# A change to a kernel

A Trainium2 kernel in raw Bass. Each change is traced through the code before it is run; then its result is given, and at the end why.

## The inputs

From the reference program:

~~~python
kernel_name = 'mk_adj_preln_d1_adj_512_c38185'
_drawn_inputs = setup_inputs
def setup_inputs(seed: int = 0):
    np.random.seed(seed)
    _w = jnp.asarray
    def _rec_inputs():
        import jax
        import jax.numpy as jnp
        _gk = jax.random.key(seed)
        x = -0.0005963 + 1.001 * jax.random.normal(jax.random.fold_in(_gk, 1), (6144, 512), jnp.float32)
        _w = (1.0 + jnp.arange(6144, dtype=jnp.float32)) ** -0.5
        _w = _w / _w.mean()
        _pij = jnp.clip(0.000651042 * _w[:, None] * _w[None, :], 0.0, 1.0)
        _a = jax.random.uniform(jax.random.fold_in(_gk, 2), (6144, 6144)) < _pij
        adj = _a.astype(jnp.int32)
        return x, adj
    x, adj = _rec_inputs()
    def _L0_gnn_setup():
        import jax, jax.numpy as jnp
        import numpy as np
        N = 6144
        IN_FEATS = 512
        OUT_FEATS = 64
        NHEADS = 8
        ALPHA = 0.2
        NEG_BIG = -9000000000000000.0
        key = jax.random.key(seed)
        k_x, k_adj, k_w, k_a1, k_a2 = jax.random.split(key, 5)
        x = jax.random.normal(k_x, (N, IN_FEATS), dtype=jnp.float32)
        adj = jax.random.randint(k_adj, (N, N), 0, 2, dtype=jnp.int32)
        gain = 1.414
        bw = gain * np.sqrt(6.0 / (IN_FEATS + OUT_FEATS))
        W = jax.random.uniform(k_w, (NHEADS, IN_FEATS, OUT_FEATS), jnp.float32, -bw, bw)
        ba = gain * np.sqrt(6.0 / (OUT_FEATS + 1))
        a1 = jax.random.uniform(k_a1, (NHEADS, OUT_FEATS), jnp.float32, -ba, ba)
        a2 = jax.random.uniform(k_a2, (NHEADS, OUT_FEATS), jnp.float32, -ba, ba)
        return {'x': x, 'adj': adj, 'W': W, 'a1': a1, 'a2': a2}
    _L0_gnn_all = _L0_gnn_setup()
    _L0_gnn_in = {k: v for k, v in _L0_gnn_all.items() if k in ('W', 'a1', 'a2', )}
    del _L0_gnn_all
    return {
        "x": x,
        "adj": adj,
        "L0_gnn_W": _L0_gnn_in["W"],
        "L0_gnn_a1": _L0_gnn_in["a1"],
        "L0_gnn_a2": _L0_gnn_in["a2"],
    }
def setup_inputs(seed=0):
    import zlib
    import numpy as np
    out = dict(_drawn_inputs(seed))
    spreads = {}
    factors = {}
    for name, (base, spread) in spreads.items():
        noise = np.random.default_rng([zlib.crc32(name.encode()), seed]).standard_normal(out[name].shape)
        drawn = base * np.exp(spread * noise) if base else spread * noise
        out[name] = jnp.asarray(drawn.astype(out[name].dtype))
    for name, factor in factors.items():
        out[name] = (out[name] * factor).astype(out[name].dtype)
    return out
~~~

## The kernel

This version passes the check below. Parts that the changes do not touch are left out, as marked.

~~~python
import concourse.bass as bass
from concourse import mybir
from contextlib import ExitStack
F32 = mybir.dt.float32
BF16 = mybir.dt.bfloat16
I32 = mybir.dt.int32
ALU = mybir.AluOpType
ACT = mybir.ActivationFunctionType
AX = mybir.AxisListType
P = 128
N = 6144
D = 512
H = 8
F = 64
HF = H * F
TILES = N // P
# ... lines 17 to 23 left out
INFO = 2 + 2 * H
GROUP = 1024
GROUPS = N // GROUP
XB = 6
EARLY = 30
HALF = N // 2
# ... lines 30 to 35 stand in the diff
    marks = sorted(marks)
    kept = [0]
    for m in marks[1:]:
        if m - kept[-1] >= narrowest:
            kept.append(m)
    return list(zip(kept[:-1], kept[1:]))
def even_shares(shares):
    marks = [max(8 * PACK * (k > 0), N * k * k // (shares * shares)) for k in range(shares + 1)]
# ... lines 44 to 46 left out
        self.tile, self.lo, self.hi, self.slots = tile, lo, hi, slots
        self.direct, self.rest = blocks
        self.segments = [s for s in segments if lo <= s[0] < hi]
        self.kind, self.place, self.first, self.last = kind, place, first, last
# ... lines 51 to 55 left out
def make_visits():
# ... lines 57 to 61 left out
    half = even_shares(16)
# ... lines 63 to 71 left out
VISITS = make_visits()
V = len(VISITS)
SLOTS = {"A": 40, "B": 24, "C": 16}
# ... lines 75 to 77 left out
LAYOUTS = {1: even_shares(16), 2: even_shares(8), 12: even_shares(4)}
# ... lines 79 to 85 left out
        self.parts, self.group, self.tile, self.kind, self.slots = parts, group, v.tile, v.kind, v.slots
        self.direct, self.rest, self.first, self.last = v.direct, v.rest, v.first, v.last
# ... lines 88 to 90 left out
        self.directs, self.rests = self.n * v.direct, self.n * v.rest
# ... lines 92 to 104 left out
UNITS = make_units()
U = len(UNITS)
GROUPED = [u for u in UNITS if u.last]
BLOCKS = max(u.blocks for u in UNITS)
# ... lines 109 to 124 left out
def segments_of(t):
    return [(lo // PACK, hi // PACK) for lo, hi in LAYOUTS[layout_of(t)]]
def buffer_of(i):
    return i % 6 if i < 2 * EARLY else (i - 2 * EARLY) % 3
def occupant(i):
    return max((k for k in range(i) if buffer_of(k) == buffer_of(i)), default=None)
def adj_landed(i):
    return 16 * sum(buffer_of(k) == buffer_of(i) for k in range(i + 1))
def steps_of(t):
    return sum(2 * (v.slots // 8) - 1 for v in VISITS if v.tile == t)
def cut_count(t):
    return sum(steps_of(s) for s in range(1, t))
# ... lines 137 to 142 left out
def load_adj(sp, sb, adj, i):
    u, t = buffer_of(i), i // 2
    if occupant(i) is not None:
        sp.wait_ge(sb["checked"], occupant(i) + 1)
        if occupant(i) < 2:
            sp.wait_ge(sb["keyed"], 1)
    sp.dma_start(sb["adj_rows"][u][:], adj[t * P:(t + 1) * P, i % 2 * HALF:(i % 2 + 1) * HALF]).then_inc(sb["adj_loaded"][u], 16)
def pack(nc, act, sb, t, half):
    i = 2 * t + half
    act.wait_ge(sb["adj_loaded"][buffer_of(i)], adj_landed(i))
    if t >= 3:
        act.wait_ge(sb["searched"], t - 2)
    if i:
        act.wait_ge(sb["checked"], i)
# ... lines 157 to 162 stand in the diff
    if n == 0 and t >= 3:
        dve.wait_ge(sb["cands_ready"], t - 2)
    ins = nc.vector.max(sb["best"][:, t % 2, 8 * n:8 * n + 8], sb["packed"][:, t % 2, lo:hi])
    if n == len(segments_of(t)) - 1:
        ins.then_inc(sb["best_found"], 1)
def search(nc, dve, sb, t, n):
    lo, hi = segments_of(t)[n]
# ... lines 170 to 172 left out
    ins = nc.vector.max_index(sb["places"][:, t % 2, 8 * n:8 * n + 8], sb["best"][:, t % 2, 8 * n:8 * n + 8], sb["packed"][:, t % 2, lo:hi])
    if n == len(segments_of(t)) - 1:
        ins.then_inc(sb["searched"], 1)
def rank(nc, dve, sb, t, n):
    cut = cut_count(t)
    for v in (v for v in VISITS if v.tile == t):
# ... lines 179 to 182 left out
        first = 8 * PACK * next(s for s, seg in enumerate(LAYOUTS[layout_of(t)]) if seg[0] == v.lo)
        part = sb["cands"][:, t % 2, first:first + 8 * PACK * len(v.segments)]
        best = sb["info" + v.kind][:, v.place, 8 * (n // 2):8 * (n // 2) + 8]
        if n:
            dve.wait_ge(sb["cut_step"], cut + n)
# ... lines 188 to 199 left out
def rise(nc, dve, sb, t):
# ... lines 201 to 203 left out
    for v, first, segments in shares_of(t):
        places = sb["places"][:, t % 2, 8 * first:8 * (first + segments)].unsqueeze(1).to_broadcast([P, PACK, 8 * segments])
        ins = nc.vector.scalar_tensor_tensor(by_byte(sb["risen"], first, segments), places, float(PACK),
                                             by_byte(sb["bases"][layout_of(t)], first, segments), ALU.mult, ALU.add)
    ins.then_inc(sb["rose"], 1)
def candidates(nc, dve, sb, t):
# ... lines 210 to 212 left out
    for v, first, segments in shares_of(t):
        found = sb["best"][:, t % 2, 8 * first:8 * (first + segments)].bitcast(mybir.dt.uint8).rearrange("p (w b) -> p b w", b=PACK)
        ins = nc.vector.scalar_tensor_tensor(by_byte(sb["cands"][:, t % 2], first, segments), found, 81.0,
                                             by_byte(sb["risen"], first, segments), ALU.is_equal, ALU.mult)
    ins.then_inc(sb["cands_ready"], 1)
def scan_step(nc, dve, sb, t, n, first):
    segments = len(segments_of(t))
    if n < segments:
        greatest(nc, dve, sb, t, n)
        if t > first and n == 0:
            rise(nc, dve, sb, t - 1)
        if t > first and n == 1:
            candidates(nc, dve, sb, t - 1)
        return
    search(nc, dve, sb, t, n - segments)
    if t > first:
        steps, n = steps_of(t - 1), n - segments
        for m in range(steps * n // segments, steps * (n + 1) // segments):
            rank(nc, dve, sb, t - 1, m)
def rank_last(nc, dve, sb, t):
    rise(nc, dve, sb, t)
    candidates(nc, dve, sb, t)
    for n in range(steps_of(t)):
        rank(nc, dve, sb, t, n)
def spread_over(costs, rounds):
    whole, done, rounds_of = sum(costs), 0.0, []
    for c in costs:
        rounds_of.append(min(rounds - 1, int((done + c / 2) / whole * rounds)))
        done += c
    return rounds_of
def scan_cost(t, n):
    segments = segments_of(t)
    lo, hi = segments[n % len(segments)]
    return 0.3 + 0.00107 * (hi - lo)
def setup(nc, sb, x, adj, W, a1, a2):
    with ExitStack() as ctx:
# ... lines 249 to 251 left out
        product_done, folded = (ctx.enter_context(nc.semaphore(n)) for n in ("product_done", "folded"))
        block = ctx.enter_context(nc.Block())
        @block.sync
        def _(sp):
            sp.dma_start(sb["x_rows"][:, 0], x[0:P]).then_inc(sb["x_loaded"][0], 16)
            sp.dma_start(a_rows[:, 0], broadcast_rows(a1)).then_inc(a_loaded, 16)
            sp.dma_start(a_rows[:, 1], broadcast_rows(a2)).then_inc(a_loaded, 16)
            for kc in range(KC):
                sp.dma_start(sb["W"][:, kc, :].rearrange("p (h f) -> p h f", h=H),
                             W[:, kc * P:(kc + 1) * P, :].rearrange("h p f -> p h f")).then_inc(w_loaded, 16)
            for u in range(1, 3):
                sp.dma_start(sb["x_rows"][:, u], x[u * P:(u + 1) * P]).then_inc(sb["x_loaded"][u], 16)
            load_adj(sp, sb, adj, 0)
            load_adj(sp, sb, adj, 1)
            for u in range(3, XB):
                sp.dma_start(sb["x_rows"][:, u], x[u * P:(u + 1) * P]).then_inc(sb["x_loaded"][u], 16)
            for i in range(2, 6):
                load_adj(sp, sb, adj, i)
        @block.gpsimd
        def _(pool):
            nc.gpsimd.memset(sb["ones"][:], 1.0).then_inc(ones_set, 1)
            pool.wait_ge(ones_set, 1)
            nc.gpsimd.affine_select(out=sb["ident"][:], in_=sb["ones"][:], compare_op=ALU.is_equal, fill=0.0,
                                    base=0, pattern=[[-1, P]], channel_multiplier=1)
            nc.gpsimd.iota(sb["digits"][:], [[1, N]], base=1, channel_multiplier=0, allow_small_or_imprecise_dtypes=True)
            for t, segments in LAYOUTS.items():
                for _, first, count in shares_of(t):
                    for b in range(PACK):
# ... lines 280 to 285 stand in the diff
                dve.wait_ge(product_done, kc + 1)
                nc.vector.tensor_reduce(sb["Wa"][:, kc, :], product[:, kc % 2].rearrange("p a h f -> p (a h) f"),
                                        AX.X, ALU.add).then_inc(folded, 1)
            dve.wait_ge(a_loaded, 32)
            for kc in range(KC):
                dve.wait_ge(w_loaded, 16 * KC)
                if kc >= 2:
                    dve.wait_ge(folded, kc - 1)
                nc.vector.tensor_tensor(product[:, kc % 2], sb["W"][:, kc, :].rearrange("p (h f) -> p h f", h=H)
                                        .unsqueeze(1).to_broadcast([P, 2, H, F]), a_rows[:], ALU.mult).then_inc(product_done, 1)
                if kc >= 1:
                    fold(kc - 1)
            fold(KC - 1)
def count_early(nc, dve, sb, crowd_done, shares, filled, counted):
    E, n = EARLY_VISITS, [0]
    used = {kind: sb["used" + kind] for kind, _, _ in EARLY_KINDS}
    degree, listed, empty, rising, in_slots, in_rows = (sb[name] for name in ("degree", "listed", "empty", "rising_col", "in_slots", "in_rows"))
    def did(ins):
        n[0] += 1
        ins.then_inc(counted, 1)
# ... lines 306 to 308 left out
    dve.wait_ge(sb["cut_step"], cut_count(EARLY))
    dve.wait_ge(sb["checked"], 2 * EARLY)
    for kind, v0, v1 in EARLY_KINDS:
        did(nc.vector.tensor_scalar(used[kind][:], sb["info" + kind][:, 0:v1 - v0, 0:SLOTS[kind]], 0.0, None, ALU.is_gt))
    did(nc.vector.tensor_reduce(in_rows[:], sb["sums"][:, 0:EARLY], AX.X, ALU.add))
# ... lines 314 to 334 left out
def project_and_scan(nc, sb, x, adj, table, out):
# ... lines 336 to 338 left out
    dve_items = [("key", g, 1.15) for g in range(GROUPS)]
# ... lines 340 to 343 left out
    dve_round = spread_over([c for _, _, c in dve_items], TILES)
    rounds_of = {t: [r for (kind, what, _), r in zip(dve_items, dve_round) if kind == "scan" and what[0] == t] for t in range(1, EARLY)}
    rounds_of[0] = [r for (kind, _, _), r in zip(dve_items, dve_round) if kind == "key"]
    scanned_in = {t: r[-1] for t, r in rounds_of.items()}
    act_items = [(t, half) for t in range(EARLY) for half in range(2)]
    act_round = [max(0, rounds_of[t][0] - 1) for t, half in act_items]
    assert all(act_round[2 * t] >= scanned_in[t - 2] for t in range(2, EARLY))
    with ExitStack() as ctx:
        def buf(name, shape, dtype=F32):
            return ctx.enter_context(nc.sbuf_tensor(name, shape, dtype))
        def psum(name, shape):
            return ctx.enter_context(nc.psum_tensor(name, shape, F32))
        def sem(name):
            return ctx.enter_context(nc.semaphore(name))
        stats = buf("stats", [P, TILES, 6])
        both, gap = buf("both", [P, TILES, 3]), buf("gap", [P, TILES, 3])
# ... lines 360 to 362 left out
        keys = buf("keys", [P, N])
        crowd = buf("crowd", [P, 2, SEGMENTS * 8])
        found = buf("found", [P, 2, SLOTS["A"]])
# ... lines 366 to 373 left out
        block = ctx.enter_context(nc.Block())
        @block.sync
        def _(sp):
            for t in range(TILES):
                if t >= 1:
                    sp.wait_ge(h_copied, t)
                    sp.dma_start(table[(t - 1) * P + 1:t * P + 1], h_rows[:, (t - 1) % HB]).then_inc(stored[(t - 1) % HB], 16)
                if t + XB < TILES:
                    sp.wait_ge(norm_done, t + 1)
                    sp.dma_start(x_rows[:, t % XB], x[(t + XB) * P:(t + XB + 1) * P]).then_inc(x_loaded[t % XB], 16)
                for i in range(6, 2 * EARLY + 3):
                    if act_round[occupant(i)] == t:
                        load_adj(sp, sb, adj, i)
                if t % 2 == 0 and 1 <= t // 2 <= len(COPIED):
                    copy_nodes(sp, sb, x, out, COPIED[t // 2 - 1])
            sp.wait_ge(h_copied, TILES)
            sp.dma_start(table[(TILES - 1) * P + 1:N + 1], h_rows[:, (TILES - 1) % HB]).then_inc(stored[(TILES - 1) % HB], 16)
            for u in range(HB):
                sp.wait_ge(stored[u], 16 * (TILES // HB))
# ... lines 393 to 406 left out
                ins = nc.vector.scalar_tensor_tensor(keys[:, cols], sb["adj_rows"][half][:, g * GROUP - half * HALF:(g + 1) * GROUP - half * HALF],
                                                     float(STEP), sb["digits"][:, cols], ALU.mult, ALU.add)
# ... lines 409 to 509 left out
                        mm = nc.tensor.transpose(psT[:, t % 2, kc], normed[:, t % 2, kc * P:(kc + 1) * P], sb["ident"][:])
# ... lines 511 to 570 left out
def plan(nc, sb, table):
    E, kinds = EARLY_VISITS, EARLY_KINDS
    with ExitStack() as ctx:
        def buf(name, shape, dtype=F32):
            return ctx.enter_context(nc.sbuf_tensor(name, shape, dtype))
        def sem(name):
            return ctx.enter_context(nc.semaphore(name))
        half, listed, in_slots, in_rows = buf("half", [P, E]), sb["listed"], sb["in_slots"], sb["in_rows"]
        most, hi_lo, ext = buf("most", [P, 2 * H]), buf("hi_lo", [H, 2]), buf("ext", [H, 2 * H])
        bound8, spread = buf("bound8", [P, 2 * H]), buf("spread", [P, H])
        raw, bound, flags = buf("raw", [P, TILES, H]), sb["bound"], sb["flags"]
# ... lines 582 to 584 left out
        psC = ctx.enter_context(nc.psum_tensor("psC2", [P, 512], F32))
        psD = ctx.enter_context(nc.psum_tensor("psD2", [P, 512], F32))
        made, step, summed, stored = sem("made"), sem("step"), sem("summed"), sem("mean_stored")
        most_ready, extremes_ready = sem("most_ready"), sem("extremes_ready")
        mean_ready = sem("mean_ready")
        block = ctx.enter_context(nc.Block())
        @block.gpsimd
        def _(pool):
            nc.gpsimd.memset(mean_row[:, 1], 0.0)
# ... lines 594 to 599 stand in the diff
            def did(ins):
                n[0] += 1
                ins.then_inc(step, 1)
            def settle():
                dve.wait_ge(step, n[0])
            did(nc.vector.tensor_reduce(most[:, 0:H], S2(sb).rearrange("p t h -> p h t"), AX.X, ALU.max))
# ... lines 606 to 612 left out
            did(nc.vector.tensor_scalar(ext[:, 0:H], sb["ident"][0:H, 0:H], hi_lo[:, 0:1], None, ALU.mult))
            did(nc.vector.tensor_scalar(ext[:, H:2 * H], sb["ident"][0:H, 0:H], hi_lo[:, 1:2], None, ALU.mult))
# ... lines 615 to 660 left out
        def _(pe):
            pe.wait_ge(made, 1)
            nc.tensor.matmul(psA[:, 0:E], sb["earlier"][:], listed[:], start=True, stop=True)
            nc.tensor.matmul(psB[:, 0:E], sb["ones"][:], listed[:], start=True, stop=True).then_inc(summed, 1)
            pe.wait_ge(most_ready, 1)
            nc.tensor.transpose(psC[0:H, 0:P], most[:, 0:H], sb["ident"][:])
            nc.tensor.transpose(psC[0:H, P:2 * P], most[:, H:2 * H], sb["ident"][:]).then_inc(summed, 1)
            pe.wait_ge(extremes_ready, 1)
            nc.tensor.matmul(psD[:, 0:2 * H], sb["ones"][0:H, :], ext[:], start=True, stop=True).then_inc(summed, 1)
            nc.tensor.matmul(psC[:, 0:HF], sb["ones"][:], sb["node_sum"][:], start=True, stop=True).then_inc(summed, 1)
        @block.sync
        def _(sp):
            sp.wait_ge(mean_ready, 1)
            sp.dma_start(table[N + 1:N + 2], mean_row[:, 0]).then_inc(stored, 16)
            sp.dma_start(table[0:1], mean_row[:, 1]).then_inc(stored, 16)
            sp.wait_ge(stored, 32)
# ... lines 677 to 689 stand in the diff
        at, places, olds = 0, [], []
        for u, w in enumerate(UNITS):
            at = at if at + w.blocks <= size else 0
            old = [k for k in range(u) if places[k] < at + w.blocks and at < places[k] + UNITS[k].blocks]
            places.append(at)
            olds.append(max(old, default=-1))
            at += w.blocks
        return places, olds
    node_at, node_old = ring(RING)
    with ExitStack() as ctx:
        def buf(name, shape, dtype=F32):
            return ctx.enter_context(nc.sbuf_tensor(name, shape, dtype))
        def psum(name, shape):
            return ctx.enter_context(nc.psum_tensor(name, shape, F32))
        def sem(name):
            return ctx.enter_context(nc.semaphore(name))
# ... lines 706 to 710 left out
        slot = buf("slot", [P, RESTS])
        chosen = buf("chosen", [P, RESTS * 40])
        column = buf("list_column", [P, AHEAD, RESTS], mybir.dt.uint32)
        nodes = buf("nodes", [P, RING, TABLE])
        to_row = buf("to_row", [P, TURNS, RESTS, P])
        score = buf("score", [P, 3, BLOCKS, H])
        recip, agg = buf("recip", [P, 2, H]), buf("agg", [P, 2, 2, HF])
        result = buf("result", [P, 4, 2, HF])
# ... lines 719 to 726 stand in the diff
        squared, owners, looked_up, facts_done = sem("squared"), sem("owners"), sem("looked_up"), sem("facts_done")
        sides_done = sem("sides_done")
        front_step, columns, added_s, leaky, shifted = sem("front_step"), sem("columns"), sem("added_s"), sem("leaky"), sem("shifted")
        turned, weights, weighted, summed = sem("turned"), sem("weights"), sem("weighted"), sem("rows_summed")
        weights_kept = sem("weights_kept")
        below_done, agg_done, grown_done = sem("below_done"), sem("agg_done"), sem("grown_done")
# ... lines 733 to 738 stand in the diff
        def out_written(g):
            return 16 * sum(lies_in_output(v) == lies_in_output(GROUPED[g]) for v in GROUPED[g % 4:g + 1:4])
        owned = [sum(w.n for w in UNITS[:u]) for u in range(U + 1)]
        def landed(u):
            return 16 * sum(w.blocks for w in UNITS[u % AHEAD:u + 1:AHEAD])
        def looked(array, w, more=INFO):
            width = w.slots + more
            return array[:, 0:w.rests * width].rearrange("p (q c) -> p q c", c=width)
# ... lines 747 to 756 left out
        def _(pool):
            nc.gpsimd.iota(edge_no[:], [[1, longest * P]], base=0, channel_multiplier=0, allow_small_or_imprecise_dtypes=True).then_inc(made, 1)
            nc.gpsimd.iota(list_no[:], [[P, longest]], base=0, channel_multiplier=1, allow_small_or_imprecise_dtypes=True).then_inc(made, 1)
# ... lines 760 to 792 left out
        def _(sp):
            for u in range(U):
                for i in range(2 * EARLY + 3, 2 * TILES):
                    if max(0, act_round[i - 3 - 2 * EARLY]) == u:
                        load_adj(sp, sb, adj, i)
            for k in range(4):
                sp.wait_ge(stored[k], 16 * sum(not lies_in_output(w) for w in GROUPED[k::4]))
                sp.wait_ge(laid[k], 16 * sum(lies_in_output(w) for w in GROUPED[k::4]))
        @block.scalar
        def _(act):
            def square(u):
# ... lines 804 to 810 left out
                for i, v in enumerate(w.parts):
                    nc.scalar.activation(owner[:, u % 2, i * w.rest * P:(i + 1) * w.rest * P], edge_no[:, 0:w.rest * P], ACT.Square,
                                         bias=sb["neg_centre"][:, v:v + 1]).then_inc(squared, 1)
            def facts_out(u):
# ... lines 815 to 823 left out
                nc.scalar.activation(looked(facts[:, u % AHEAD], w, 2), looked(psC, w)[:, :, 0:s + 2], ACT.Copy).then_inc(facts_done, 1)
                nc.scalar.activation(sides[:, u % AHEAD, w.directs:w.blocks], looked(psC, w)[:, :, s + 2:s + INFO], ACT.Copy).then_inc(sides_done, 1)
            def grow(g):
# ... lines 827 to 830 left out
                nc.scalar.activation(result[:, o, 0:w.tiles], agg[:, g % 2, 0:w.tiles], ACT.Relu, scale=-1.0).then_inc(below_done, 1)
                act.wait_ge(below_done, g + 1)
                nc.scalar.activation(result[:, o, 0:w.tiles], result[:, o, 0:w.tiles], ACT.Exp, scale=-1.0).then_inc(grown_done, 1)
# ... lines 834 to 838 left out
                act.dma_start(ot[:, w.tile:w.tile + w.tiles], result[:, g % 4, 0:w.tiles]).then_inc(stored[g % 4], 16)
            act.wait_ge(made, 1)
            square(0)
            square(1)
            facts_out(0)
            square(2)
# ... lines 845 to 866 stand in the diff
                store(u)
        @block.vector
        def _(dve):
            dve.wait_ge(made, 2)
            def own(u):
                if u >= U:
# ... lines 873 to 879 left out
            def front(u):
# ... lines 881 to 885 left out
                pick = chosen[:, 0:q * s].rearrange("p (q s) -> p q s", s=s)
# ... lines 887 to 924 left out
            def weigh(u):
# ... lines 926 to 928 left out
                for lo, hi in ((0, w.directs), (w.directs, w.blocks)):
                    rows = by_head(nodes[:, n0 + lo:n0 + hi, 0:HF])
                    nc.vector.tensor_tensor(rows, rows, psW[:, lo:hi].unsqueeze(3).to_broadcast([P, hi - lo, H, F]),
                                            ALU.mult).then_inc(weighted, 1)
            def normalise(g):
# ... lines 934 to 936 left out
                nc.vector.reciprocal(recip[:, 0:w.tiles], psP[:, o, 1:1 + w.tiles, LOW:TABLE - LOW]).then_inc(recips, 1)
# ... lines 938 to 940 left out
                for k, sums in enumerate((psP[:, o, 0, 0:w.tiles * LOW].rearrange("p (a d) -> p a d", a=w.tiles), psP[:, o, 1:1 + w.tiles, 0:LOW])):
                    ins = nc.vector.tensor_tensor(by_half(agg[:, o, 0:w.tiles, k * LOW:(k + 1) * LOW]), by_half(sums),
                                                  recip[:, 0:w.tiles, k * H // 2:(k + 1) * H // 2].unsqueeze(3)
                                                  .to_broadcast([P, w.tiles, H // 2, F]), ALU.mult)
                ins.then_inc(agg_done, 1)
            def finish(g):
                w, o = GROUPED[g], g % 4
# ... lines 948 to 953 stand in the diff
                ins.then_inc(late_step, 1)
            def settle():
# ... lines 956 to 962 stand in the diff
                for v0, v1 in runs(E, V, lambda v: v.direct):
                    d = VISITS[v0].direct
                    did(nc.vector.tensor_copy(rising[:, v0 - E:v1 - E, 0:d], info[:, v0 - FIRST["C"]:v1 - FIRST["C"], 0:d]))
                settle()
# ... lines 967 to 980 stand in the diff
                settle()
                did(nc.vector.tensor_copy(sb["column"][:, E:V], rising[:]))
                did(nc.vector.tensor_tensor(sb["half_sq"][:, E:V], half[:], half[:], ALU.mult))
            def place_late():
                info, s, flags = sb["infoC"], SLOTS["C"], sb["flags"]
                settle()
# ... lines 987 to 994 left out
                nc.vector.tensor_scalar(sb["neg_centre"][:, E:V], sb["neg_centre"][:, E:V], -1.0, 0.5,
                                        ALU.mult, ALU.add).then_inc(late_planned, 1)
                nc.vector.tensor_reduce(worst[:], flags[:], AX.X, ALU.max).then_inc(worst_ready, 1)
            own(0)
            own(1)
            front(0)
            turn(0)
            own(2)
            front(1)
            turn(1)
            for u in range(U):
# ... lines 1006 to 1022 stand in the diff
            finish(UNITS[U - 2].group)
            normalise(UNITS[U - 1].group)
            finish(UNITS[U - 1].group)
            dve.wait_ge(worst_summed, 1)
            nc.vector.tensor_scalar(flag_f[:], psC[0:1, 0:1], 0.0, None, ALU.is_gt).then_inc(late_step, 1)
            dve.wait_ge(late_step, steps[0] + 1)
            nc.vector.tensor_copy(sb["flag"][:], flag_f[:]).then_inc(late_step, 1)
        @block.tensor
        def _(pe):
            def look_up(u):
                if u >= U:
                    return
                w = UNITS[u]
                pe.wait_ge(owners, owned[u + 1])
                if u >= 1:
                    pe.wait_ge(sides_done, u)
                if u > COUNTED + 3:
                    pe.wait_ge(late_planned, 1)
                rows = looked(psC, w)
                for i, v in enumerate(w.parts):
                    for q in range(i * w.rest, (i + 1) * w.rest):
                        mm = nc.tensor.matmul(rows[:, q], owner[:, u % 2, q * P:(q + 1) * P], sb["info" + w.kind][:, VISITS[v].place],
                                              start=True, stop=True)
                mm.then_inc(looked_up, 1)
            def sum_rows(u):
                w, o, n0 = UNITS[u], UNITS[u].group % 2, node_at[u]
                if w.first and w.group >= 2:
                    pe.wait_ge(agg_done, w.group - 1)
                for i in range(w.n):
# ... lines 1052 to 1055 left out
                    for j in range(w.direct):
                        n, a = n0 + i * w.direct + j, opens and j == 0
                        nc.tensor.matmul(low, sb["ident"][:], nodes[:, n, 0:LOW], start=a, stop=False)
                        nc.tensor.matmul(high, sb["ident"][:], nodes[:, n, LOW:TABLE], start=a, stop=False)
                    pe.wait_ge(weighted, 2 * u + 2)
                    pe.wait_ge(turned, u + 1)
                    for j in range(w.rest):
                        r, z = i * w.rest + j, ends and j == w.rest - 1
                        n = n0 + w.directs + r
# ... lines 1065 to 1076 stand in the diff
                    nc.tensor.matmul(psC[:, 0:LV], sb["earlier"][:], listed[:], start=True, stop=True)
                    nc.tensor.matmul(psC[:, LV:2 * LV], sb["ones"][:], listed[:], start=True, stop=True).then_inc(late_placed, 1)
            pe.wait_ge(worst_ready, 1)
            pe.wait_ge(sides_done, U)
            nc.tensor.matmul(psC[0:1, 0:1], worst[:], sb["ones"][:, 0:1], start=True, stop=True).then_inc(worst_summed, 1)
def lay_out_s2(nc, sb, s2_rows):
    BATCH = 4
    with ExitStack() as ctx:
        s2T = ctx.enter_context(nc.sbuf_tensor([H, N], F32))
        ps = ctx.enter_context(nc.psum_tensor([P, 2, 512], F32))
# ... lines 1087 to 1089 left out
        stored = ctx.enter_context(nc.semaphore())
        stored_too = ctx.enter_context(nc.semaphore("stored_too"))
        block = ctx.enter_context(nc.Block())
        @block.tensor
        def _(pe):
            for b in range(TILES // BATCH):
                if b >= 2:
                    pe.wait_ge(copied_odd if b % 2 else copied, b // 2)
                for j in range(BATCH):
                    mm = nc.tensor.transpose(ps[0:H, b % 2, j * P:(j + 1) * P], S2(sb)[:, b * BATCH + j], sb["ident"][:])
                mm.then_inc(transposed, 1)
        @block.vector
        def _(dve):
            for b in range(0, TILES // BATCH, 2):
                dve.wait_ge(transposed, b + 1)
                nc.vector.tensor_copy(s2T[:, b * 512:(b + 1) * 512], ps[0:H, 0]).then_inc(copied, 1)
        @block.scalar
        def _(act):
            for b in range(1, TILES // BATCH, 2):
                act.wait_ge(transposed, b + 1)
                nc.scalar.activation(s2T[:, b * 512:(b + 1) * 512], ps[0:H, 1], ACT.Copy).then_inc(copied_odd, 1)
        @block.sync
        def _(sp):
            sp.wait_ge(copied, TILES // BATCH // 2)
            sp.wait_ge(copied_odd, TILES // BATCH // 2)
            sp.dma_start(s2_rows[0:H // 2], s2T[0:H // 2]).then_inc(stored, 16)
            sp.wait_ge(stored, 16)
        @block.gpsimd
        def _(pool):
            pool.wait_ge(copied, TILES // BATCH // 2)
            pool.wait_ge(copied_odd, TILES // BATCH // 2)
            pool.dma_start(s2_rows[H // 2:H], s2T[H // 2:H]).then_inc(stored_too, 16)
            pool.wait_ge(stored_too, 16)
def dense_attention(nc, sb, x, adj, table, s2_rows, out):
    PAIR = 2
    PAIRS = H // PAIR
    BANKS = N // 512
    with ExitStack() as ctx:
        s2b = ctx.enter_context(nc.sbuf_tensor([P, PAIR, N], F32))
        h_pair = ctx.enter_context(nc.sbuf_tensor([P, TILES, PAIR * F], F32))
        adj_rows = ctx.enter_context(nc.sbuf_tensor([P, N], I32))
# ... lines 1131 to 1134 left out
        rowsum = ctx.enter_context(nc.sbuf_tensor([P, PAIR], F32))
        recip = ctx.enter_context(nc.sbuf_tensor([P, PAIR], F32))
        probsT = ctx.enter_context(nc.sbuf_tensor([P, 2, 512], F32))
        x_part = ctx.enter_context(nc.sbuf_tensor([P, PAIR * F], F32))
        fin = ctx.enter_context(nc.sbuf_tensor([P, 4, PAIR * F], F32))
        psT = ctx.enter_context(nc.psum_tensor([P, 2, 512], F32))
        psO = ctx.enter_context(nc.psum_tensor([P, 2, 512], F32))
        sem = lambda name: ctx.enter_context(nc.semaphore(name))
        pair_loaded, adj_loaded, x_loaded = sem("pair_loaded"), sem("adj_loaded"), sem("x_loaded")
# ... lines 1144 to 1149 left out
        block = ctx.enter_context(nc.Block())
# ... lines 1151 to 1217 left out
        def _(act):
            with act.Fori(0, PAIRS) as g:
                with act.Fori(0, TILES) as t:
                    step = g * TILES + t
                    for u in range(PAIR):
                        act.wait_ge(max_done, 2 * step + u + 1)
                        nc.scalar.activation(probs[:, u], probs[:, u], ACT.Exp, bias=rowmax[:, u:u + 1],
                                             accum_out=rowsum[:, u:u + 1]).then_inc(probs_done, 1)
                    act.wait_ge(fin_neg, 2 * step + 2)
                    nc.scalar.activation(fin[:, 2], fin[:, 1], ACT.Exp).then_inc(fin_exp, 1)
        @block.tensor
        def _(pe):
            pe.sem_inc(summed_bank, 1)
            with pe.Fori(0, PAIRS) as g:
                with pe.Fori(0, TILES) as t:
                    step = g * TILES + t
                    pe.wait_ge(pair_loaded, 48 * g + 48)
                    pe.wait_ge(fin_neg, 2 * step + 1)
                    for u in range(PAIR):
                        pe.wait_ge(probs_done, 2 * step + u + 1)
                        def turn_bank(b):
# ... lines 1239 to 1241 left out
                            for j in range(4):
                                mm = nc.tensor.transpose(psT[:, b % 2, j * P:(j + 1) * P],
                                                         probs[:, u, (4 * b + j) * P:(4 * b + j + 1) * P], sb["ident"][:])
                            mm.then_inc(transposed, 1)
                        def sum_bank(b):
                            k = 2 * BANKS * step + u * BANKS + b
                            pe.wait_ge(probsT_done, k + 1)
                            for j in range(4):
                                mm = nc.tensor.matmul(psO[:, u, 0:F], probsT[:, b % 2, j * P:(j + 1) * P],
# ... lines 1251 to 1255 left out
                        for b in range(BANKS):
                            if b + 1 < BANKS:
                                turn_bank(b + 1)
                            mm = sum_bank(b)
def build(nc, x, adj, W, a1, a2, out):
    table = nc.dram_tensor("table", (N + 2, TABLE), F32).ap()
    s2_rows = nc.dram_tensor("s2_rows", (H, N), F32).ap()
    with ExitStack() as ctx:
        def buf(name, shape, dtype=F32):
            return ctx.enter_context(nc.sbuf_tensor(name, shape, dtype))
        sb = {name: buf(name, shape) for name, shape in (("ident", [P, P]), ("ones", [P, P]),
                                                         ("s12", [P, 2, TILES, H]))}
        sb["flag"] = buf("flag", [1, 1], I32)
        with ExitStack() as edges:
            def tmp(name, shape, dtype=F32):
                sb[name] = edges.enter_context(nc.sbuf_tensor(name, shape, dtype))
# ... lines 1272 to 1278 left out
            tmp("row_no", [P, 1])
            tmp("flags", [P, TILES + V + H])
            tmp("bound", [P, TILES, H])
            tmp("column", [P, V, DIRECT], mybir.dt.uint32)
            widest = 8 * max(len(s) for s in LAYOUTS.values())
            tmp("best", [P, 2, widest])
            tmp("places", [P, 2, widest], mybir.dt.uint32)
# ... lines 1286 to 1295 stand in the diff
                sb[name] = edges.enter_context(nc.semaphore(name))
            sb["copied"] = edges.enter_context(nc.semaphore("nodes_copied"))
            sb["adj_loaded"] = [edges.enter_context(nc.semaphore(f"adj_loaded{u}")) for u in range(6)]
            with ExitStack() as scan:
                for name, shape, dtype in (("W", [P, KC, HF], F32), ("Wa", [P, KC, 2 * H], F32), ("x_rows", [P, XB, D], F32),
                                           ("digits", [P, N], F32), ("node_sum", [P, HF], F32), ("adj_rows3", [P, HALF], I32),
                                           ("adj_rows4", [P, HALF], I32), ("adj_rows5", [P, HALF], I32)):
                    sb[name] = scan.enter_context(nc.sbuf_tensor("sb_" + name, shape, dtype))
                sb["adj_rows"] = [sb[f"adj_rows{k}"] for k in range(6)]
                sb["x_loaded"] = [scan.enter_context(nc.semaphore(f"x_loaded{u}")) for u in range(XB)]
                for kind, v0, v1 in EARLY_KINDS:
                    sb["used" + kind] = scan.enter_context(nc.sbuf_tensor("used" + kind, [P, v1 - v0, SLOTS[kind]], F32))
# ... lines 1308 to 1338 left out
~~~

## The check

Each version is built for the chip and then run in the instruction-level simulator with its race detector on. The run must end, and the outputs must be finite and agree with the reference within bounds. A version can fail by a data race, a semaphore race, a deadlock, NaN or inf, wrong values, a read of memory that it has not written, or a refusal by the build. The simulator fills memory that was never written with NaN and refuses most reads of bytes that still belong to an earlier tile. The race detector takes semaphore waits and drains, with what follows from them, as order. Queue order serves between TensorE's matmuls and transposes, except in the row-tile case below; on another engine it does not order a compute instruction's write after an earlier compute instruction's read, whatever the distance. It also counts as data races, when nothing orders them, two engines on one PSUM bank and 32-partition quadrant, reads included; two matmuls from different row tiles of one tiling mode into one bank and quadrant; and two Pool instructions in which different Q7 cores both read or both write the same 16 partitions, the cores being counted from each operand's start partition. A wait on an engine's compute instruction covers its earlier compute instructions. Most reads of SBUF or PSUM bytes last written under another tensor's name are refused, padding included.

## Change 1, to the kernel above

~~~diff
--- before.py
+++ after.py
@@ -30,6 +30,15 @@
 COPY_TILES, COPY_ROWS = 2, 8
 COPIED = tuple(range(0, 22, COPY_TILES)) + (46,)
 PACK = 4
+FP8 = mybir.dt.float8e4
+PAIRS = 4
+WORDS = HALF // (2 * PAIRS)
+UNIT = 1472
+LIFT = UNIT * 2 * sum(8 ** k for k in range(PAIRS))
+KEYS = 24
+CHOICES = KEYS * 2 * PAIRS
+LATE = TILES - EARLY
+PICK_STEPS = 8
 def cuts(shares, inside=(), narrowest=8):
     marks = {0, N} | set(range(0, N, 512)) | set(inside)
     marks |= {narrowest * round(N * (k / shares) ** 2 / narrowest) for k in range(1, shares)}
@@ -157,6 +166,15 @@
     words = sb["packed"][:, t % 2, half * HALF // PACK:(half + 1) * HALF // PACK]
     nc.scalar.activation(words.bitcast(mybir.dt.uint8), sb["adj_rows"][buffer_of(i)][:], ACT.Square, bias=sb["eight"][:], scale=-17.0,
                          accum_out=sb["sums"][:, t, half:half + 1]).then_inc(sb["checked"], 1)
+def sign(nc, act, sb, i, folded):
+    t, half, late = i // 2, i % 2, i - 2 * EARLY
+    act.wait_ge(sb["adj_loaded"][buffer_of(i)], adj_landed(i))
+    act.wait_ge(sb["checked"], i)
+    if late >= 4:
+        act.wait_ge(folded, late - 3)
+    signs = sb["packed"][:, t % 2, half * HALF // PACK:(half + 1) * HALF // PACK].bitcast(FP8)
+    nc.scalar.activation(signs, sb["adj_rows"][buffer_of(i)][:], ACT.Sign, bias=sb["below_one"][:],
+                         accum_out=sb["sums"][:, t, half:half + 1], saturate=False).then_inc(sb["checked"], 1)
 def greatest(nc, dve, sb, t, n):
     lo, hi = segments_of(t)[n]
     dve.wait_ge(sb["checked"], 2 * t + 1 if hi <= HALF // PACK else 2 * t + 2)
@@ -280,6 +298,7 @@
                         for s in range(count):
                             nc.gpsimd.memset(by_byte(sb["bases"][t], first, count)[:, b, 8 * s:8 * s + 8], float(1 + b + segments[first + s][0]))
             nc.gpsimd.memset(sb["eight"][:], 8.0)
+            nc.gpsimd.memset(sb["below_one"][:], -0.5)
         @block.vector
         def _(dve):
             def fold(kc):
@@ -594,6 +613,21 @@
             nc.gpsimd.affine_select(out=sb["earlier"][:], in_=sb["ones"][:], compare_op=ALU.is_gt, fill=0.0,
                                     base=0, pattern=[[1, P]], channel_multiplier=-1).then_inc(made, 1)
             nc.gpsimd.iota(sb["row_no"][:], [[0, 1]], base=1, channel_multiplier=1, allow_small_or_imprecise_dtypes=True).then_inc(made, 1)
+            nc.gpsimd.memset(sb["two_ones"], 1.0)
+            nc.gpsimd.iota(sb["word_no"], [[WORDS // 2, 2], [0, WORDS // 2]], base=0, channel_multiplier=0,
+                           allow_small_or_imprecise_dtypes=True).then_inc(made, 1)
+            pool.wait_ge(made, 3)
+            nc.gpsimd.iota(sb["word_no"][0:1], [[0, 2], [1, WORDS // 2]], base=0, channel_multiplier=0, allow_small_or_imprecise_dtypes=True)
+            for half, first, count in ((0, 0, KEYS * 2 // 3), (1, KEYS * 2 // 3, KEYS // 3)):
+                nc.gpsimd.iota(sb["origin"][:, first:first + count], [[0, count], [2 * WORDS, PAIRS], [1, 2]],
+                               base=HALF * half + 1 + 2 * LIFT, channel_multiplier=0, allow_small_or_imprecise_dtypes=True)
+            for k in range(PAIRS):
+                nc.gpsimd.memset(sb["masks"][:, k, 0:1], 1 << 3 * k)
+                nc.gpsimd.memset(sb["masks"][:, k, 1:2], 6 << 3 * k)
+        @block.scalar
+        def _(act):
+            for k in range(PAIRS):
+                nc.scalar.activation(sb["digit"][:, k], sb["ident"][:], ACT.Copy, scale=float(2 ** (25 + 3 * k)))
         @block.vector
         def _(dve):
             n = [0]
@@ -677,13 +711,9 @@
 def attend_edges(nc, sb, x, adj, table, out):
     AHEAD, TURNS, RING, LOW = 3, 4, 36, HF // 2
     late = next(u for u, w in enumerate(UNITS) if w.tile >= EARLY)
-    COUNTED = late - 6
-    dve_items = [(t, n) for t in range(EARLY, TILES) for n in range(2 * len(segments_of(t)))]
-    dve_round = spread_over([scan_cost(*item) for item in dve_items], COUNTED)
-    rounds_of = {t: [r for (s, _), r in zip(dve_items, dve_round) if s == t] for t in range(EARLY, TILES)}
-    scanned_in = {t: r[-1] for t, r in rounds_of.items()}
-    act_items = [(t, half) for t in range(EARLY, TILES) for half in range(2)]
-    act_round = [rounds_of[t][0] - 1 for t, half in act_items]
+    COUNTED = LATE
+    assert COUNTED <= late - 6
+    act_round = [(i - 1) // 2 for i in range(2 * LATE)]
     E = next(k for k, v in enumerate(VISITS) if v.tile >= EARLY)
     LV, E0 = V - E, E - FIRST["C"]
     def ring(size):
@@ -719,8 +749,11 @@
         used, degree, half, listed, empty = (buf(n, [P, LV] + more) for n, more in (
             ("late_used", [SLOTS["C"]]), ("late_degree", []), ("late_half", []), ("late_listed", []), ("late_empty", [])))
         rising, late_sums, worst, flag_f = buf("late_rising", [P, LV, DIRECT]), buf("late_sums", [P, LV]), buf("worst", [P, 1]), buf("flag_f", [1, 1])
-        psC, psP = psum("psC", [P, 512]), psum("psP", [P, 2, 3, 512])
-        psW = psum("psW", [P, 64, H])
+        psC, psP, psK = psum("psC", [P, 512]), psum("psP", [P, 2, 3, 512]), psum("psK", [P, 512])
+        psW = psC[:, 512 - BLOCKS * H:].rearrange("p (b h) -> p b h", h=H)
+        assert max(w.rests * (w.slots + INFO) for w in UNITS) <= 512 - BLOCKS * H
+        keys, code, word = buf("word_keys", [P, KEYS]), buf("code", [P, KEYS], I32), buf("word", [P, KEYS])
+        places, hits = buf("word_columns", [P, KEYS, 2 * PAIRS]), buf("hits", [P, KEYS, 2 * PAIRS], I32)
         gathered = [sem(f"gathered{u}") for u in range(AHEAD)]
         x_added, stored, laid = ([sem(f"{n}{u}") for u in range(4)] for n in ("x_added", "out_stored", "out_added"))
         made = sem("counted")
@@ -733,6 +766,7 @@
         recips, bent = sem("recips"), sem("bent")
         late_step, late_counted, late_placed, late_planned = sem("late_step"), sem("late_counted"), sem("late_placed"), sem("late_planned")
         worst_ready, worst_summed, late_cleared = sem("worst_ready"), sem("worst_summed"), sem("late_cleared")
+        folded, topped, picked = sem("folded"), sem("topped"), sem("picked")
         block = ctx.enter_context(nc.Block())
         xt = x.rearrange("(t p) d -> p t d", p=P)
         ot = out.rearrange("(t p) d -> p t d", p=P)
@@ -845,22 +879,20 @@
             facts_out(1)
             square(3)
             facts_out(2)
-            for item, r in zip(act_items, act_round):
-                if r < 0:
-                    pack(nc, act, sb, *item)
+            sign(nc, act, sb, 2 * EARLY, folded)
             for u, w in enumerate(UNITS):
-                due = [item for item, r in zip(act_items, act_round) if r == u]
+                due = [2 * EARLY + n for n, r in enumerate(act_round) if n and r == u]
                 act.wait_ge(shifted, u + 1)
                 nc.scalar.activation(psW[:, 0:w.blocks], score[:, 2, 0:w.blocks], ACT.Exp).then_inc(weights, 1)
                 nc.scalar.activation(nodes[:, node_at[u]:node_at[u] + w.blocks, HF:TABLE], score[:, 2, 0:w.blocks], ACT.Exp).then_inc(weights_kept, 1)
                 facts_out(u + 3)
                 square(u + 4)
-                for item in due[:1]:
-                    pack(nc, act, sb, *item)
+                for i in due[:1]:
+                    sign(nc, act, sb, i, folded)
                 if u >= 1 and UNITS[u - 1].last:
                     grow(UNITS[u - 1].group)
-                for item in due[1:]:
-                    pack(nc, act, sb, *item)
+                for i in due[1:]:
+                    sign(nc, act, sb, i, folded)
                 store(u - 4)
             grow(UNITS[U - 1].group)
             for u in range(U - 4, U):
@@ -948,6 +980,38 @@
                 dve.wait_ge(grown_done, g + 1)
                 nc.vector.scalar_tensor_tensor(result[:, o, 0:w.tiles], result[:, o, 0:w.tiles], -1.0, agg[:, g % 2, 0:w.tiles],
                                                ALU.add, ALU.max).then_inc(bent, 1)
+            def top(n, half):
+                dve.wait_ge(folded, 2 * n + half + 1)
+                if half:
+                    ins = nc.vector.max(keys[:, 16:24], psK[:, 0:WORDS])
+                else:
+                    nc.vector.max(keys[:, 0:8], psK[:, 0:WORDS // 2])
+                    ins = nc.vector.max(keys[:, 8:16], psK[:, WORDS // 2:WORDS])
+                ins.then_inc(topped, 1)
+            def pick(n):
+                step = PICK_STEPS * n
+                found = sb["cands"][:, 0, 0:CHOICES]
+                best = sb["infoC"][:, E0 + n, 0:SLOTS["C"]]
+                by_word = [P, KEYS, 2 * PAIRS]
+                dve.wait_ge(topped, 2 * n + 2)
+                nc.vector.tensor_scalar(code[:], keys[:], float(LIFT + 100), 1.0 / UNIT, ALU.add, ALU.mult).then_inc(picked, 1)
+                dve.wait_ge(picked, step + 1)
+                nc.vector.scalar_tensor_tensor(word[:], code[:], -float(UNIT), keys[:], ALU.mult, ALU.add).then_inc(picked, 1)
+                nc.vector.tensor_tensor(hits[:], code[:].unsqueeze(2).to_broadcast(by_word),
+                                        sb["masks"][:].rearrange("p k b -> p (k b)").unsqueeze(1).to_broadcast(by_word),
+                                        ALU.bitwise_and).then_inc(picked, 1)
+                dve.wait_ge(picked, step + 2)
+                nc.vector.scalar_tensor_tensor(places[:], word[:].unsqueeze(2).to_broadcast(by_word), 2.0, sb["origin"],
+                                               ALU.mult, ALU.add).then_inc(picked, 1)
+                dve.wait_ge(picked, step + 4)
+                nc.vector.scalar_tensor_tensor(found, hits[:].rearrange("p w c -> p (w c)"), 0.0, places[:].rearrange("p w c -> p (w c)"),
+                                               ALU.is_gt, ALU.mult).then_inc(picked, 1)
+                dve.wait_ge(picked, step + 5)
+                nc.vector.max(best[:, 0:8], found).then_inc(picked, 1)
+                dve.wait_ge(picked, step + 6)
+                nc.vector.match_replace(found, best[:, 0:8], found, 0.0).then_inc(picked, 1)
+                dve.wait_ge(picked, step + 7)
+                nc.vector.max(best[:, 8:16], found).then_inc(picked, 1)
             steps = [0]
             def did(ins):
                 steps[0] += 1
@@ -956,7 +1020,7 @@
                 dve.wait_ge(late_step, steps[0])
             def count_late():
                 info, s, flags = sb["infoC"], SLOTS["C"], sb["flags"]
-                dve.wait_ge(sb["cut_step"], cut_count(TILES))
+                dve.wait_ge(picked, PICK_STEPS * LATE)
                 dve.wait_ge(sb["checked"], 2 * TILES)
                 dve.wait_ge(late_cleared, 1)
                 did(nc.vector.tensor_scalar(used[:], info[:, E0:E0 + LV, 0:s], 0.0, None, ALU.is_gt))
@@ -967,14 +1031,14 @@
                 did(nc.vector.tensor_reduce(degree[:], used[:], AX.X, ALU.add))
                 did(nc.vector.tensor_reduce(late_sums[:], sb["sums"][:, EARLY:TILES], AX.X, ALU.add))
                 settle()
-                did(nc.vector.tensor_scalar(late_sums[:], late_sums[:], -64.0 * N, None, ALU.add))
+                did(nc.vector.tensor_scalar(late_sums[:], late_sums[:], float(N), None, ALU.add))
                 did(nc.vector.tensor_tensor(listed[:], degree[:], sb["taken"][:, E:V], ALU.subtract))
                 did(nc.vector.tensor_scalar(empty[:], degree[:], 0.0, None, ALU.is_equal))
                 settle()
                 nc.vector.tensor_scalar(listed[:], listed[:], 0.0, None, ALU.max).then_inc(late_counted, 1)
                 did(nc.vector.scalar_tensor_tensor(rising[:, :, 0:1], empty[:].unsqueeze(2), float(N + 1), rising[:, :, 0:1],
                                                    ALU.mult, ALU.add))
-                did(nc.vector.scalar_tensor_tensor(flags[:, EARLY:TILES], degree[:], 17.0, late_sums[:],
+                did(nc.vector.scalar_tensor_tensor(flags[:, EARLY:TILES], degree[:], 2.0, late_sums[:],
                                                    ALU.mult, ALU.not_equal))
                 dve.wait_ge(late_counted, 1)
                 did(nc.vector.tensor_scalar(half[:], listed[:], 0.5, None, ALU.mult))
@@ -1006,17 +1070,19 @@
                 front(u + 2)
                 score_edges(u)
                 own(u + 3)
+                if 1 <= u <= LATE:
+                    top(u - 1, 1)
                 if u >= 2 and UNITS[u - 2].last:
                     finish(UNITS[u - 2].group)
                 weigh(u)
                 turn(u + 2)
                 if u >= 1 and UNITS[u - 1].last:
                     normalise(UNITS[u - 1].group)
-                for (t, n), r in zip(dve_items, dve_round):
-                    if r == u:
-                        scan_step(nc, dve, sb, t, n, EARLY)
+                if 1 <= u <= LATE:
+                    pick(u - 1)
+                if u < LATE:
+                    top(u, 0)
                 if u == COUNTED:
-                    rank_last(nc, dve, sb, TILES - 1)
                     count_late()
                 if u == COUNTED + 1:
                     place_late()
@@ -1065,12 +1131,27 @@
                         nc.tensor.matmul(low, to_row[:, u % TURNS, r], nodes[:, n, 0:LOW], start=False, stop=z)
                         mm = nc.tensor.matmul(high, to_row[:, u % TURNS, r], nodes[:, n, LOW:TABLE], start=False, stop=z)
                 mm.then_inc(summed, 1)
+            def fold(n, half):
+                i = 2 * n + half
+                pe.wait_ge(sb["checked"], 2 * EARLY + i + 1)
+                if i:
+                    pe.wait_ge(topped, i)
+                pairs = sb["packed"][:, n % 2, half * HALF // PACK:(half + 1) * HALF // PACK].bitcast(BF16)
+                nc.tensor.matmul(psK[:, 0:WORDS], sb["two_ones"], sb["word_no"], start=True, stop=False)
+                for k in range(PAIRS):
+                    mm = nc.tensor.matmul(psK[:, 0:WORDS], sb["digit"][:, k], pairs[:, k * WORDS:(k + 1) * WORDS],
+                                          start=False, stop=(k == PAIRS - 1))
+                mm.then_inc(folded, 1)
             look_up(0)
             look_up(1)
             look_up(2)
             for u in range(U):
                 look_up(u + 3)
+                if u < LATE:
+                    fold(u, 0)
                 sum_rows(u)
+                if u < LATE:
+                    fold(u, 1)
                 if u == COUNTED:
                     pe.wait_ge(late_counted, 1)
                     pe.wait_ge(sides_done, u + 4)
@@ -1286,10 +1367,16 @@
             tmp("risen", [P, PACK * widest])
             tmp("cands", [P, 2, PACK * widest])
             tmp("eight", [P, 1])
+            tmp("below_one", [P, 1])
+            tmp("masks", [P, PAIRS, 2], I32)
             tmp("packed", [P, 2, N // PACK])
             for t, segments in LAYOUTS.items():
                 tmp(f"bases{t}", [P, 8 * PACK * len(segments)])
             sb["bases"] = {t: sb[f"bases{t}"] for t in LAYOUTS}
+            sb["digit"] = sb["bases1"][:, 0:PAIRS * P // 2].bitcast(BF16).rearrange("p (k c) -> p k c", k=PAIRS)
+            sb["word_no"] = sb["bases2"][0:2, 0:WORDS // 2].bitcast(BF16)
+            sb["two_ones"] = sb["bases12"][0:2, 0:P // 2].bitcast(BF16)
+            sb["origin"] = sb["risen"][:, 0:CHOICES].rearrange("p (w c) -> p w c", w=KEYS)
             for k in range(3):
                 tmp(f"adj_rows{k}", [P, HALF], I32)
             for name in ("keyed", "best_found", "searched", "checked", "cands_ready", "cut_step", "rose"):
~~~

### Trace

1. The diff, hunk by hunk.
- Constants: `PAIRS` 4, `WORDS` = 3072 // 8 = 384, `UNIT` 1472, `LIFT` = 1472·2·585 = 1722240, `KEYS` 24, `CHOICES` 192. `LATE` = 48 − 30 = 18.
- `sign`: ScalarE writes `packed` as fp8 and `sums`, and increments `checked`. It waits on `adj_loaded`, `checked`, `folded`.
- `setup`: Pool memset of `below_one`.
- `plan`: Pool writes `two_ones`, `word_no`, `origin`, `masks`, with one more `made`. A new ScalarE block writes `digit`.
- `attend_edges`: `COUNTED` = 18, `act_round` = (i−1)//2.
- PSUM: new `psK`. `psW` becomes the tail of `psC`. New SBUF `keys`, `code`, `word`, `places`, `hits`.
- Semaphores `folded`, `topped`, `picked`.
- ScalarE loop: `pack` becomes `sign`.
- VectorE `top` and `pick`.
- `count_late` waits on `picked` and takes the constants `N` and 2.0.
- VectorE loop: `top`/`pick` replace `scan_step` and `rank_last`.
- TensorE `fold` into `psK`.
- `build`: `below_one`, `masks`, and views of `bases1`, `bases2`, `bases12`, `risen`.

2. PSUM space. Before: `psC` 1 bank, `psP` 6 banks, `psW` 64·8·4 = 2048 bytes, total 8. After: `psC` 1, `psP` 6, `psK` 1, total 8. It fits.

3. Bank of `psC`. `psC` is `[P, 512]` fp32, one bank. `psW = psC[:, 512 - BLOCKS * H:]` now lies in it. The assert keeps the columns apart from the lookup rows. The Trainium skill, "PSUM — Partial Sum Buffer", states that two engines on the same bank and quadrant collide even at disjoint columns, reads included. The users in trip u:
- TensorE `look_up(u + 3)` writes `rows[:, q]`.
- ScalarE writes `psW[:, 0:w.blocks]` and reads `looked(psC, w)` in `facts_out(u + 3)`.
- VectorE `weigh(u)` reads `psW[:, lo:hi]` over all 128 partitions.

4. TensorE against ScalarE, u = 0. `look_up(3)` waits `owners >= owned[4]` and `sides_done >= 3`.
- `sides_done` reaches 3 at `facts_out(2)`, before the ScalarE loop. It says nothing of the `Exp` into `psW` in trip 0, which comes later.
- `owners` reaches `owned[4]` at `own(3)`, which VectorE issues in trip 0 after `score_edges(0)`.
- The `Exp` waits only `shifted >= 1` in the printed lines. The increment of `shifted` is left out.
- The printed waits of `look_up` name neither `weights` nor `weights_kept`. Does `own` carry that order? Its body, lines 873 to 879, is left out.
- In the other direction, `look_up(3)` cannot precede the `Exp` by a wait: ScalarE has only `act.wait_ge(shifted, u + 1)` before it, and `look_up(3)` needs `own(3)`, issued after `score_edges(0)`.
The printed lines leave this pair unordered.

5. TensorE against VectorE, u = 0. VectorE issues `own(3)`, then `weigh(0)`. TensorE runs `look_up(3)` once `own(3)` has incremented `owners`.
- `look_up` before `weigh`? That needs a VectorE wait that covers `look_up(3)`, for example on `looked_up >= 4`, or on ScalarE work from `facts_out(3)` on. The waits of `weigh`, lines 926 to 928, are left out, and the diff does not change them although the bank becomes shared. Between `own(3)` and `weigh(0)` nothing else runs at u = 0: `top(u - 1, 1)` needs u ≥ 1, `finish` needs u ≥ 2.
- `weigh` before `look_up`? TensorE waits on `weighted` only in `sum_rows(u)`, after `look_up(u + 3)`.
The diff adds no wait for this pair. Matmul writes and VectorE reads of the bank can overlap in all four quadrants.

6. ScalarE against VectorE, u = 0. After the two `Exp`, ScalarE runs `facts_out(3)`, which reads `psC`. VectorE `weigh(0)` reads `psW`. Both follow the `Exp` and neither is shown waiting for the other. For u ≥ 1, `top(u - 1, 1)` precedes `weigh(u)` and waits `folded >= 2u`. `fold(u − 1, 1)` comes before `look_up(u + 3)` on TensorE, so it covers only `look_up(u + 2)`. The same pairs stay open in a middle trip such as u = 9, and after u = 18 even that wait is gone.

7. `plan`, Pool. `made` counts 1 (`earlier`), 2 (`row_no`), 3 (first `word_no` iota). `pool.wait_ge(made, 3)` orders the second iota on `word_no[0:1]` after the first. `word_no` is 2 × 192 fp32 = 2 × 384 bf16, and the patterns give 2·192. `origin` counts: 16 and 8 keys × 4 × 2. `digit` is 256 fp32 = 4 × 128 bf16 inside `bases1` (at least 8·4·16 = 512). All views keep their parent tensor's name. `plan` is a later block than the scan that reads `bases` and `risen`. `pe.wait_ge(made, 1)` still concerns `earlier`. No fault here.

8. `sign` and `packed`. `act_round` for n = 0..4 is −1, 0, 0, 1, 1, and n = 35 gives 17. `sign(60)` runs before the loop. Half i reuses the slot of i − 4, and `folded >= late − 3` covers fold number late − 4, the reader of that slot. `checked >= i` orders the previous `sign`. SP loads i = 63.. wait on `checked >= occupant + 1`. This closes.

9. `psK`. `fold` i waits `checked >= 61 + i` and `topped >= i`, so the previous `top` has read the bank. `top` waits `folded >= 2n + half + 1`. 384 columns fit one bank. The first matmul has `start=True`, and the others accumulate on the same columns. `pick(n)` waits `topped >= 2n + 2`. `top(n + 1, 0)` rewrites `keys` after `pick`'s waits on `step + 4` and later have covered the reads. The alternation holds from i = 0 to 35.

10. Deadlock? `fold(u, 1)` needs `top(u, 0)`, at the end of VectorE trip u, which needs `fold(u, 0)`, issued before `sum_rows(u)`. `fold(u, 0)` needs `top(u − 1, 1)`, early in VectorE trip u, and `sign` 2u from ScalarE trip u − 1. That `sign` needs `folded >= 2u − 3`, met in TensorE trip u − 2. `picked` reaches 8·18 = 144 at u = 18, before `count_late`. No cycle appears in the printed lines.

11. Counts. With bias −0.5, `Sign` gives ±1, and a row sums to 2·degree − N. Adding N gives 2·degree, matching the factor 2.0. On `saturate=False` with an fp8 output the Trainium skill does not say.

12. Weighing. Space, `packed`, `psK` and the semaphore chains close. The move of `psW` into the bank of `psC` puts three engines on one bank, and the diff adds no wait among `look_up(u + 3)`, `weigh(u)` and `facts_out(u + 3)`. This is met in trip u = 0, ahead of any value fault in `pick`. The forecast is a PSUM bank conflict reported as a data race.

Verdict before the run: it fails with a data race (chance of passing: 6 in 100).

### Result

The version failed with a data race.

~~~text
PsumBankConflict: PSUM bank conflict (core 0): PE WRITE(psC) and the earlier Activation WRITE(psC) both use PSUM bank 0, partitions 0-31, and nothing orders them: the earlier instruction is Activation instruction #371 and engine PE is only synchronized with Activation instructions through #369.
Prior Instruction I-5871 : ACT Activation wait:S[shifted]>=1 out=[dt.float32@psC_set+432:[[512, 128], [1, 64]]] in=[dt.float32@score_set+160:[[240, 128], [1, 64]], 0, 1, 0] func=ActivationFunctionType.Exp  update:S[weights]++1
Current Instruction I-8019 :  PE Matmult wait:S[sides_done]>=3 out=[dt.float32@psC_set:[[512, 128], [1, 58]]] in=[dt.float32@infoA_set+348:[[464, 128], [1, 58]], dt.float32@owner_set+768:[[1536, 128], [1, 128]]] start_tensor_calc=True stop_tensor_calc=True tile_size=(128, 128) tile_position=(0, 0) 
~~~

## Trying a fix

Step 4 found this pair. The PE write waiting `sides_done` >= 3 is `look_up(3)`; Activation #371, at `psC` column 432, is the first `Exp` into `psW`, while PE knows Activation only through #369. Moving `psW` out of PSUM also closes the pairs of steps 5 and 6.

~~~diff
--- before.py
+++ after.py
@@ -751,6 +751,7 @@
         rising, late_sums, worst, flag_f = buf("late_rising", [P, LV, DIRECT]), buf("late_sums", [P, LV]), buf("worst", [P, 1]), buf("flag_f", [1, 1])
         psC, psP, psK = psum("psC", [P, 512]), psum("psP", [P, 2, 3, 512]), psum("psK", [P, 512])
-        psW = psC[:, 512 - BLOCKS * H:].rearrange("p (b h) -> p b h", h=H)
-        assert max(w.rests * (w.slots + INFO) for w in UNITS) <= 512 - BLOCKS * H
+        psW = sb["cands"][:, 1, 0:BLOCKS * H].rearrange("p (b h) -> p b h", h=H)
+        assert max(w.rests * (w.slots + INFO) for w in UNITS) <= 512
+        assert BLOCKS * H <= PACK * 8 * max(len(s) for s in LAYOUTS.values())
         keys, code, word = buf("word_keys", [P, KEYS]), buf("code", [P, KEYS], I32), buf("word", [P, KEYS])
         places, hits = buf("word_columns", [P, KEYS, 2 * PAIRS]), buf("hits", [P, KEYS, 2 * PAIRS], I32)
~~~

The weights take 80 columns of `cands[:, 1]`, which the printed late code leaves idle; `pick` uses `cands[:, 0]`. No space is added, and `psC` returns to its lookup users. `Exp` of u + 1 follows `weigh(u)` through `shifted`, as before the change. The remaining risk is a fault hidden so far: the two-row matmul in `fold`, the fp8 `Sign` output, or the first run of `pick`. These chains look closed, so passing is likelier than not. Chance of passing: 72 in 100.

The patched version passed the check.

The pass confirms that moving the weights out of PSUM cures the reported fault; the patched version was not run on a chip. It adds no wait and keeps `psK` and the folding, giving up only the packing of `psW` into `psC`. That `cands[:, 1]` is idle, and that `shifted` orders `Exp` after `weigh(u)`, rests partly on left-out lines, though the run met no race there.

## Why change 1 failed

The rule that decides the case stands in the Trainium skill, "PSUM — Partial Sum Buffer": two engines on one bank and quadrant must be ordered, even at disjoint columns. The assert on `psC` compared columns only. Before the change, `psum("psW", [P, 64, H])` gave the weights a bank of their own, so the lookups needed no order against the `Exp`.

A chip would be harmed whenever the two writes overlap (not run): that page reports status 1004 and a mostly dropped ScalarE write, measured on one host for this pairing at disjoint columns.

The trace in hindsight. Steps 3 and 4 decided it and hold: three engines on one bank, and the pair that was reported. Step 4 left open whether the unprinted body of `own` carries the order; the message settles that it does not. Steps 5 and 6 rested on the left-out waits of `weigh`. The failing run reported none of those pairs, and the patched version no longer has them. Step 11 left open `saturate=False` with an fp8 output. The patch does not touch `sign`, and the patched version passed, so the build accepts that setting and the outputs agree with the reference within bounds in the simulator.

To carry over. When a change packs one PSUM tensor into the spare columns of another's bank, list every engine that touches that bank and find what orders each pair of accesses by two engines in the same 32-partition quadrant, by a wait or by what follows from waits. An assert on disjoint columns orders nothing.
